# A change to a kernel

A Trainium2 kernel in raw Bass. Each change is traced through the code before it is run; then its result is given, and at the end why.

## The inputs

From the reference program:

~~~python
kernel_name = 'mk_vit_tower_d1_tok_img768_r4_45f281'
~~~

The reference program's inputs, by name, type and shape:

~~~text
x: float32 [32, 3, 64, 64]
L0_tok_W: float32 [192, 768]
L0_tok_b: float32 [192]
L0_attn_W_in: float32 [192, 768]
L0_attn_b_in: float32 [768]
L0_attn_conv_w: float32 [384, 1, 4]
L0_attn_conv_b: float32 [384]
L0_attn_W_x: float32 [384, 32]
L0_attn_b_x: float32 [32]
L0_attn_W_dt: float32 [384, 384]
L0_attn_b_dt: float32 [384]
L0_attn_W_out: float32 [384, 192]
L0_attn_b_out: float32 [192]
L0_ffn_ln1_w: float32 [192]
L0_ffn_ln1_b: float32 [192]
L0_ffn_ln2_w: float32 [192]
L0_ffn_ln2_b: float32 [192]
L0_ffn_attn_qkv_w: float32 [192, 576]
L0_ffn_attn_qkv_b: float32 [576]
L0_ffn_attn_proj_w: float32 [192, 192]
L0_ffn_attn_proj_b: float32 [192]
L0_ffn_w_g: float32 [192, 8]
L0_ffn_exp_fc_w: float32 [8, 192, 768]
L0_ffn_exp_fc_b: float32 [8, 1, 768]
L0_ffn_exp_proj_w: float32 [8, 768, 192]
L0_ffn_exp_proj_b: float32 [8, 1, 192]
~~~

## The kernel

This version passes the check below. Parts that the changes do not touch are left out, as marked.

~~~python
from contextlib import ExitStack
import numpy as np
import concourse.bass as bass
from concourse import mybir
from concourse.alu_op_type import AluOpType as ALU
F32 = mybir.dt.float32
BF16 = mybir.dt.bfloat16
I32 = mybir.dt.int32
ACT = mybir.ActivationFunctionType
AX_X = mybir.AxisListType.X
P = 128
B, T = 32, 16
N = B * T
NT = N // P
BT = P // T
D = 192
HALF = D // 2
PIX = 768
KP = PIX // P
PIECES = 6
INNER = 384
KI = INNER // P
S = 8
SS = S * S
TAPS = 4
HEADS, DH = 12, 16
HH = HEADS // 2
PAIR = 2 * DH
PAIRS = HALF // PAIR
U = 2
UB, UN = B // U, N // U
UT = NT // U
IP = P // PAIR
E, TOPK = 8, 2
CAP = 160
# ... lines 36 to 38 left out
QUAD = 4
REST = CAP - P
assert REST * QUAD == P
HB = 5
F = 768
KF = F // P
J = TOPK * NT
EPS = 1e-5
NEG = -1.0e30
ZERO = 256
WIN = INNER + S
PP_BIN, PP_CW, PP_CB, PP_FCB = 0, KI, KI + KI * TAPS, 2 * KI + KI * TAPS
PP_W = PP_FCB + E * KF
QP_L1W, QP_L1B, QP_L2W, QP_L2B, QP_QB, QP_KB, QP_W = 0, 2, 4, 6, 8, 10, 12
SP_DT, SP_C, SP_Z, SP_W = 0, 1, 2, 3
C_ID, C_TRI, C_ONE = 0, P, 2 * P
C_CM = 3 * P
C_TOKEN = C_CM + T
C_SLOT = C_TOKEN + NT * E * 3
C_BF = C_SLOT + CAP
C_HM = C_BF
C_BM = C_HM + 2
C_CHOICE = C_BM + 2
C_HALF = C_CHOICE + J * E
C_HOLE = C_HALF + NT
C_NHOLE = C_HOLE + E + E // QUAD
C_W = C_NHOLE + E + E // QUAD
PARTS = 3
NOWHERE = 1000.0
OUTPUTS = []
for e in range(E):
    OUTPUTS.append((e, e))
    if e % QUAD == QUAD - 1:
        OUTPUTS.append((e - QUAD + 1, e))
SENT = len(OUTPUTS) - 2
WARM = (6, 20, 4, 8, 2, 20, 4, 12, 6, 3, 7, 4, 6, 6, 0)
IDLE0, IDLE1 = (5, 19, 27), (0, 7, 15, 23, 27)
O_BANK = ((7, 0, 3, 4), (1, 2, 5, 6))
H2_BANK = (5, 6, 7, 0)
PT_BANK = (5, 6, 6, 5)
X1_BANK = (7, 0, 3, 4)
def constants():
    c = np.zeros((P, C_W), np.float32)
    p = np.arange(P)
    c[:, C_ID:C_ID + P] = np.eye(P)
# ... lines 84 to 94 left out
    c[:, C_CHOICE:C_CHOICE + J * E] = np.tile(np.arange(E), J)
# ... lines 96 to 100 left out
def vit_block(nc, patches, tok_w, w_in, w_z, w_state, w_out, qkv_w, proj_w, gate_w, fc_w, pj_w,
              pp, qp, sp_par, rows, pj_b, consts, out):
    ctx = ExitStack()
    with ctx:
        def sb(name, shape, dt=F32):
            return ctx.enter_context(nc.sbuf_tensor(name, shape, dt))
        def sem(name):
            return ctx.enter_context(nc.semaphore(name))
        choice_out = nc.dram_tensor("choice_out", (J * P + SENT * P, D), F32).ap()
        bank = [ctx.enter_context(nc.psum_tensor(f"bank{i}", [P, 512], F32)) for i in range(8)]
        cst = sb("cst", [P, C_W])
        cstb = sb("cstb", [P, C_BF], BF16)
        ppt = sb("ppt", [P, PP_W])
        qpt = sb("qpt", [HALF, QP_W])
# ... lines 115 to 119 left out
        win = sb("win", [HALF, 2, INNER])
# ... lines 121 to 123 left out
        qkvw = sb("qkvw", [HALF, 2, 3 * D])
# ... lines 125 to 130 left out
        h2 = sb("h2", [P, NT, D])
        xh = sb("xh", [P, NT, D])
        xp = sb("xp", [P, NT, D])
        x1 = sb("x1", [P, NT, D])
        st = sb("st", [P, NT, 6])
        mv = sb("mv", [P, NT, 2])
        ve = sb("ve", [P, 2 * NT])
        rstd = sb("rstd", [P, 2 * NT])
        xT = sb("xT", [HALF, 2, N])
# ... lines 140 to 190 left out
        ident = cst[:, C_ID:C_ID + P]
# ... lines 192 to 201 left out
        tok_acc, ln_T, xz_acc, st_acc, ssm_acc, qk_acc, v_acc, s_acc, p_T, o_acc, x1_acc = (sem(n) for n in (
            "tok_acc", "ln_T", "xz_acc", "st_acc", "ssm_acc", "qk_acc", "v_acc", "s_acc", "p_T", "o_acc", "x1_acc"))
        lg_acc, pos_acc, xb_acc, fc_acc, pj_acc = (sem(n) for n in ("lg_acc", "pos_acc", "xb_acc", "fc_acc", "pj_acc"))
        ln_ready, xT_act, xT_dve, conv_in, conv_out, xc_ready, small_ready = (sem(n) for n in (
            "ln_ready", "xT_act", "xT_dve", "conv_in", "conv_out", "xc_ready", "small_ready"))
# ... lines 207 to 211 left out
        xpb_ready, h2_ready, base_ready, gap_ready, wgt_ready, hotb_ready, put_ready, oh_ready = (sem(n) for n in (
            "xpb_ready", "h2_ready", "base_ready", "gap_ready", "wgt_ready", "hotb_ready", "put_ready",
            "oh_ready"))
# ... lines 215 to 221 left out
        x1_ready, put_sum, stats_ready = sem("x1_ready"), sem("put_sum"), sem("stats_ready")
        var_ready, rstd_ready = sem("var_ready"), sem("rstd_ready")
        def pT(t):
            return bank[PT_BANK[t]][:, 0:D].rearrange("p (h q) -> p h q", h=HEADS)
        block = ctx.enter_context(nc.Block())
        @block.sync
        def _(sync):
            for i in range(PIECES):
                k = slice(i * KP // PIECES, (i + 1) * KP // PIECES)
                sync.dma_start(pat[:, k, :], patches[:, k, :]).then_inc(in_tok[i], 16)
            sync.dma_start(win[:], w_in).then_inc(in_ssm, 16)
            sync.dma_start(winz[:], w_z).then_inc(in_ssm, 16)
            sync.dma_start(wst[:], w_state).then_inc(in_ssm, 16)
            sync.dma_start(wout[:], w_out).then_inc(in_ssm, 16)
            sync.dma_start(qkvw[:], qkv_w).then_inc(in_attn, 16)
            sync.dma_start(projw[:], proj_w).then_inc(in_attn, 16)
            sync.dma_start(gatew[:], gate_w).then_inc(in_attn, 16)
# ... lines 239 to 254 left out
            for t in range(NT):
                sync.wait_ge(res_ready, t + 1)
                sync.dma_start(out[t * P:(t + 1) * P, :], h2[:, t, :]).then_inc(stored, 16)
            sync.wait_ge(stored, 16 * NT)
        @block.gpsimd
        def _(pool):
            steps = [0]
            def step(ins):
                steps[0] += 1
                ins.then_inc(pool_step, 1)
                pool.wait_ge(pool_step, steps[0])
            def rstd_of(n):
                pool.wait_ge(var_ready, n)
                nc.gpsimd.tensor_tensor(rstd[:, 0:NT], ve[:, 0:NT], cst[:, C_HALF:C_HALF + NT],
                                        ALU.pow).then_inc(rstd_ready, 1)
            pool.wait_ge(in_cst, 16)
            rstd_of(1)
            pool.wait_ge(in_rows, 16)
            pool.wait_ge(ln_ready, NT)
            nc.gpsimd.tensor_tensor(h[:], h[:], row[:, 1:2, :].to_broadcast([P, NT, D]), ALU.add).then_inc(hb_ready, 1)
            rstd_of(2)
            step(nc.gpsimd.tensor_tensor(rstd[:, NT:2 * NT], ve[:, NT:2 * NT], cst[:, C_HALF:C_HALF + NT], ALU.pow))
            pool.wait_ge(h2_ready, NT)
            for t in range(NT):
                ins = nc.gpsimd.tensor_scalar(xp[:, t, :], h2[:, t, :], mv[:, t, 0:1], rstd[:, NT + t:NT + t + 1],
                                              ALU.subtract, ALU.mult)
            step(ins)
            nc.gpsimd.tensor_tensor(xp[:], xp[:], row[:, 3:4, :].to_broadcast([P, NT, D]), ALU.add).then_inc(xpb_ready, 1)
            rstd_of(3)
            pool.wait_ge(part_act, 1)
            nc.gpsimd.tensor_tensor(left, xh[:], parts[:, 0, :, :], ALU.subtract).then_inc(part_pool, 1)
            pool.wait_ge(part_act, 2)
            pool.wait_ge(part_pool, 1)
            nc.gpsimd.tensor_tensor(parts[:, 2, :, :], left, parts[:, 1, :, :], ALU.subtract).then_inc(part_pool, 1)
            nc.gpsimd.tensor_tensor(h2[:], h2[:], x1[:], ALU.add).then_inc(base_ready, 1)
            pool.wait_ge(zero_rows, 16)
            for n in range(SENT):
                pool.wait_ge(put_ready, n + 1)
                pool.wait_ge(y_ready, n + 1)
                nc.gpsimd.indirect_dma_start(
                    out=choice_out, out_offset=bass.IndirectOffsetOnAxis(ap=put[:, n:n + 1], axis=0),
                    in_=y_rows[:, n, :], in_offset=None).then_inc(scattered, 16)
        @block.scalar
        def _(act):
            for i in range(PIECES):
                k = slice(i * KP // PIECES, (i + 1) * KP // PIECES)
                act.dma_start(tokw[:, k, :], tok_w[:, k, :]).then_inc(in_tok[i], 16)
            act.dma_start(cst[:], consts).then_inc(in_cst, 16)
            act.dma_start(ppt[:], pp).then_inc(in_small, 16)
            act.dma_start(qpt[:], qp).then_inc(in_small, 16)
            act.dma_start(spt[:], sp_par).then_inc(in_small, 16)
            act.dma_start(row[:], rows.partition_broadcast(P)).then_inc(in_rows, 16)
            act.wait_ge(zeros_ready, 1)
            nc.scalar.activation(sz[:, 0:1], zeros[0:SS, 0:1], ACT.Silu)
            act.wait_ge(in_cst, 16)
            nc.scalar.activation(cstb[:], cst[:, 0:C_BF], ACT.Copy).then_inc(cstb_ready, 1)
            act.wait_ge(ln_T, 1)
            nc.scalar.activation(xT[:, 0, :], bank[4][0:HALF, :], ACT.Copy).then_inc(xT_act, 1)
            act.wait_ge(bcw_ready, 1)
            for m in range(KI):
                act.wait_ge(xz_acc, m + 1)
                nc.scalar.activation(conv[:, 0, m, :], bank[(6 + m) % 8][:], ACT.Identity,
                                     bias=ppt[:, PP_BIN + m:PP_BIN + m + 1]).then_inc(conv_in, 1)
                own = PP_CW + m * TAPS + TAPS - 1
                nc.scalar.activation(conv[:, 1, m, :], bank[(6 + m) % 8][:], ACT.Identity, scale=ppt[:, own:own + 1],
                                     bias=bcw[:, m:m + 1]).then_inc(conv_in, 1)
            act.wait_ge(xz_acc, KI + 1)
            for m in range(KI):
                act.wait_ge(conv_out, m + 1)
                nc.scalar.activation(xc[:, m, :], conv[:, 1, m, :], ACT.Silu,
                                     bias=ppt[:, PP_CB + m:PP_CB + m + 1]).then_inc(xc_ready, 1)
                if m == 0:
                    nc.scalar.activation(sz[:], bank[1][0:SS, :], ACT.Silu, bias=spt[0:SS, SP_Z:SP_Z + 1]).then_inc(
                        sz_ready, 1)
            act.wait_ge(xrep_acc, 1)
            nc.scalar.activation(xrep[SS:2 * SS, :], bank[3][SS:2 * SS, :], ACT.Copy).then_inc(xrep_ready, 1)
            act.wait_ge(st_acc, 1)
            act.wait_ge(small_ready, 2)
            nc.scalar.activation(decay[:], bank[2][0:SS, :], ACT.Sigmoid, scale=-1.0, bias=ndtb[:]).then_inc(decay_ready, 1)
            for t in range(NT):
                act.wait_ge(ssm_acc, t + 1)
                act.wait_ge(stats_ready, t + 1)
                nc.scalar.activation(h2[:, t, :], bank[H2_BANK[t]][:, 0:D], ACT.Copy).then_inc(h2_ready, 1)
            act.wait_ge(ln_T, 3)
            nc.scalar.activation(xT[:, 0, :], bank[1][0:HALF, :], ACT.Identity, scale=qpt[:, QP_L1W:QP_L1W + 1],
                                 bias=qpt[:, QP_L1B:QP_L1B + 1]).then_inc(xT_act, 1)
            act.wait_ge(qk_acc, 1)
            act.wait_ge(small_ready, 2)
            for a in range(2):
                nc.scalar.activation(qx[:, 0, :, a, :], bank[3][0:HALF, :].rearrange("p (b q) -> p b q", b=B),
                                     ACT.Identity, scale=hmask[:, a:a + 1], bias=qbm[:, a:a + 1]).then_inc(qx_act, 1)
            act.wait_ge(qk_acc, 4)
            nc.scalar.activation(kT[:, 1, :], bank[6][0:HALF, :], ACT.Identity,
                                 bias=qpt[:, QP_KB + 1:QP_KB + 2]).then_inc(kT_act, 1)
            def spread_probabilities(t):
                act.wait_ge(p_T, t + 1)
                for a in range(2):
                    nc.scalar.activation(px[:, t, :, a, :], pT(t), ACT.Copy, scale=bmask[:, a:a + 1]).then_inc(
                        px_act, 1)
            def outputs_of_even_heads(u):
                act.wait_ge(o_acc, u + 1)
                for i in range(IP):
                    nc.scalar.activation(o_half[:, u, i, :], bank[O_BANK[u][i]][0:HALF, 0:P], ACT.Copy,
                                         scale=bmask[0:HALF, 0:1]).then_inc(o_ready, 1)
            act.wait_ge(shifted, 1)
            nc.scalar.activation(prob[:, 0, :], prob[:, 0, :], ACT.Exp).then_inc(exp_ready, 1)
            for t in range(NT // U):
                spread_probabilities(t)
            act.wait_ge(shifted, 2)
            nc.scalar.activation(prob[:, 1, :], prob[:, 1, :], ACT.Exp).then_inc(exp_ready, 1)
            outputs_of_even_heads(0)
            spread_probabilities(NT - 1)
            outputs_of_even_heads(1)
            act.wait_ge(ln_T, 5)
            nc.scalar.activation(xT[:, 0, :], bank[1][0:HALF, :], ACT.Identity, scale=qpt[:, QP_L2W:QP_L2W + 1],
                                 bias=qpt[:, QP_L2B:QP_L2B + 1]).then_inc(xT_act, 1)
            act.wait_ge(ln_ready, 3 * NT)
            nc.scalar.activation(parts[:, 0, :, :], xh[:], ACT.Copy).then_inc(part_act, 1)
            act.wait_ge(part_pool, 1)
            nc.scalar.activation(parts[:, 1, :, :], left, ACT.Copy).then_inc(part_act, 1)
            act.wait_ge(gap_ready, 1)
            for k in range(TOPK):
                nc.scalar.activation(wgt[:, k * NT:(k + 1) * NT], gap[:], ACT.Sigmoid,
                                     scale=(1.0, -1.0)[k]).then_inc(wgt_ready, 1)
            for e in range(E):
                for m in range(2):
# ... lines 381 to 385 left out
                    for n in range(KF // 2):
                        f = m * KF // 2 + n
                        nc.scalar.activation(
                            hid[:, e % HB, f, :], bank[2 * (e % 2) + m][:, n * CAP:(n + 1) * CAP], ACT.Gelu,
                            bias=ppt[:, PP_FCB + e * KF + f:PP_FCB + e * KF + f + 1]).then_inc(hid_ready, 1)
        @block.tensor
        def _(pe):
            mm = nc.tensor.matmul
            def keep_warm(to, n):
                for _ in range(n):
                    mm(to[:], zeros_b[:, 0:P], zeros_b[:], start=True, stop=True)
            def transpose_halves(to, src, signal, ready):
                for c in range(2):
                    for t in range(NT):
                        if c == 0:
                            ready(t)
                        ins = nc.tensor.transpose(to[c][0:HALF, t * P:(t + 1) * P], src[:, t, c * HALF:(c + 1) * HALF],
                                                  ident)
                    ins.then_inc(signal, 1)
            def normalised(n):
                return lambda t: pe.wait_ge(ln_ready, n * NT + t + 1)
            pe.wait_ge(zeros_ready, 1)
            keep_warm(bank[7], WARM[0])
            for i in range(PIECES - 2):
                pe.wait_ge(in_tok[i], 32)
                for t in range(NT):
                    mm(bank[t][:, 0:D], pat[:, i, t * P:(t + 1) * P], tokw[:, i, :], start=(i == 0), stop=False)
            pe.wait_ge(in_tok[PIECES - 2], 32)
            pe.wait_ge(in_tok[PIECES - 1], 32)
            for t in range(NT):
                for i in (PIECES - 2, PIECES - 1):
                    ins = mm(bank[t][:, 0:D], pat[:, i, t * P:(t + 1) * P], tokw[:, i, :],
                             start=False, stop=(i == PIECES - 1))
                ins.then_inc(tok_acc, 1)
            pe.wait_ge(in_cst, 16)
            keep_warm(bank[7], WARM[1])
            transpose_halves((bank[4], bank[5]), xh, ln_T, normalised(0))
            pe.wait_ge(in_ssm, 64)
            keep_warm(bank[3], WARM[2])
            pe.wait_ge(xT_act, 1)
            pe.wait_ge(xT_dve, 1)
            for m in range(KI):
                for c in range(2):
                    ins = mm(bank[(6 + m) % 8][:], win[:, c, m * P:(m + 1) * P], xT[:, c, :], start=(c == 0), stop=(c == 1))
                ins.then_inc(xz_acc, 1)
            for c in range(2):
                ins = mm(bank[1][0:SS, :], winz[:, c, :], xT[:, c, :], start=(c == 0), stop=(c == 1))
            ins.then_inc(xz_acc, 1)
            keep_warm(bank[3], WARM[3])
            for k in range(KI):
# ... lines 436 to 442 left out
                if k in (0, KI - 1):
                    ins.then_inc((xrep_acc, None, c_acc)[k], 1)
            pe.wait_ge(hb_ready, 1)
            for t in range(NT):
                mm(bank[H2_BANK[t]][:, 0:D], ident, h[:, t, :], start=True, stop=False)
            keep_warm(bank[1], WARM[4])
            pe.wait_ge(g_ready, 1)
            for t in range(NT):
                mm(bank[H2_BANK[t]][:, 0:D], cz[:, t * P:(t + 1) * P], wout[:], start=False, stop=True).then_inc(ssm_acc, 1)
            keep_warm(bank[3], WARM[5])
            transpose_halves((bank[1], bank[2]), xh, ln_T, normalised(1))
            keep_warm(bank[3], WARM[6])
            pe.wait_ge(in_attn, 48)
            pe.wait_ge(xT_act, 2)
            pe.wait_ge(xT_dve, 2)
            def query_or_key(kind, c, k):
                at = kind * D + c * HALF
                ins = mm(bank[3 + 2 * kind + c][0:HALF, :], qkvw[:, k, at:at + HALF], xT[:, k, :],
                         start=(k == 0), stop=(k == 1))
                if k == 1:
                    ins.then_inc(qk_acc, 1)
            def values(t):
                for k in range(2):
                    ins = mm(bank[(7, 0)[t // 2]][:, (t % 2) * D:(t % 2 + 1) * D], xT[:, k, t * P:(t + 1) * P],
                             qkvw[:, k, 2 * D:3 * D], start=(k == 0), stop=(k == 1))
                ins.then_inc(v_acc, 1)
            def scores(c, b):
                u, at = b // UB, c * UN + b % UB * T
                for i in range(PAIRS):
                    r = slice(i * PAIR, (i + 1) * PAIR)
                    ins = mm(bank[1 + u][r, at:at + T], qx[r, c, b, :, :].rearrange("p h q -> p (h q)"),
                             kT[r, c, b * T:(b + 1) * T], start=False, stop=(c == 1 and b % UB == UB - 1),
                             skip_group_check=True, tile_position=(i * PAIR, i * PAIR))
                if c == 1 and b % UB == UB - 1:
                    ins.then_inc(s_acc, 1)
            for kind in range(2):
                for k in range(2):
                    query_or_key(kind, 0, k)
            pe.wait_ge(cstb_ready, 1)
            for u in range(U):
                mm(bank[1 + u][0:HALF, :], cstb[0:HALF, C_ID:C_ID + HALF],
                   cstb[0:HALF, C_CM:C_CM + T].unsqueeze(1).to_broadcast([HALF, B, T]), start=True, stop=False,
                   skip_group_check=True)
            values(0)
# ... lines 487 to 503 left out
            def transpose_probabilities(u):
                pe.wait_ge(prob_ready, u + 1)
                for t in range(u * UT, (u + 1) * UT):
                    for c in range(2):
                        at = c * UN + t % UT * P
                        ins = nc.tensor.transpose(bank[PT_BANK[t]][:, c * HALF:(c + 1) * HALF], prob[:, u, at:at + P],
                                                  ident[0:HALF, 0:HALF])
                    ins.then_inc(p_T, 1)
            def attend(u):
                for t in range(u * UT, (u + 1) * UT):
                    if t == NT - 2:
                        pe.wait_ge(px_dve, 1)
                    else:
                        pe.wait_ge(px_act, 2 * min(t + 1, NT - 1))
                for t in range(u * UT, (u + 1) * UT):
                    for pair in range(HEADS // 2):
                        c, g = pair // PAIRS, pair % PAIRS
                        for i in range(IP):
                            r = slice(i * PAIR, (i + 1) * PAIR)
                            if (pair, i) == (HEADS // 4, 0):
                                keep_warm(bank[(6, 3)[u]], WARM[14])
                            ins = mm(bank[O_BANK[u][i]][g * PAIR:(g + 1) * PAIR, 0:2 * P].rearrange(
                                         "p (h k n) -> p h k n", h=2, k=2 * UT)[:, :, t % UT * 2 + c, :],
                                     v[r, t, pair * PAIR:(pair + 1) * PAIR],
                                     px[r, t, 2 * pair:2 * pair + 2, :, :].rearrange("p h a q -> p h (a q)"),
                                     start=True, stop=True, tile_position=(i * PAIR, g * PAIR))
                ins.then_inc(o_acc, 1)
            def project_attention(u):
                pe.wait_ge(oT_ready, IP * (u + 1))
                for t in range(u * UT, (u + 1) * UT):
                    for k in range(2):
                        ins = mm(bank[X1_BANK[t]][:, 0:D], oT[:, 2 * t + k, :, :].rearrange("p i n -> p (i n)"), projw[:, k, :],
                                 start=(k == 0), stop=(k == 1))
                    ins.then_inc(x1_acc, 1)
# ... lines 538 to 542 left out
            keep_warm(bank[6], WARM[12])
            transpose_probabilities(1)
            project_attention(0)
            keep_warm(bank[1], WARM[13])
            attend(1)
            project_attention(1)
            keep_warm(bank[5], WARM[7])
            transpose_halves((bank[1], bank[2]), xh, ln_T, normalised(2))
            pe.wait_ge(xT_act, 3)
            pe.wait_ge(xT_dve, 3)
            for t in range(NT):
                for k in range(2):
                    for j in range(QUAD):
                        at = t * P + j * REST
                        ins = mm(bank[3][j * REST:(j + 1) * REST, t * E:(t + 1) * E], xT[:, k, at:at + REST],
                                 gatew[:, k, :], start=(k == 0), stop=(k == 1), tile_position=(0, j * REST))
            ins.then_inc(lg_acc, 1)
            keep_warm(bank[4], WARM[8])
# ... lines 561 to 602 left out
            def hidden(e):
                pe.wait_ge(xbT_ready, 2 * (e + 1))
                pe.wait_ge(in_fc[e], 16)
                if e >= 2:
                    pe.wait_ge(hid_ready, KF * (e - 1))
                for f in range(KF):
                    to = bank[2 * (e % 2) + f // (KF // 2)][:, f % (KF // 2) * CAP:(f % (KF // 2) + 1) * CAP]
                    for c in range(2):
                        ins = mm(to, fcw[:, e, c, f * P:(f + 1) * P], xbT[:, e % 2, c, :], start=(c == 0), stop=(c == 1))
                    if f % (KF // 2) == KF // 2 - 1:
                        ins.then_inc(fc_acc, 1)
# ... lines 614 to 650 left out
        def _(dve):
            V = nc.vector
            steps, sums = [0], [0]
            def step(ins):
                steps[0] += 1
                ins.then_inc(dve_step, 1)
                dve.wait_ge(dve_step, steps[0])
            norms = [0]
            def layer_norm(src, to, both=False, added=None, summed=None, copied=None):
                for t in range(NT):
                    if added:
                        added(t)
                    ins = V.bn_stats(st[:, t, :], summed(t) if summed else src[:, t, :])
                    if summed:
                        ins.then_inc(stats_ready, 1)
                if not summed:
                    step(ins)
                else:
                    dve.wait_ge(stats_ready, NT)
                for t in range(NT):
                    ins = V.bn_aggr(mv[:, t, :], st[:, t, :])
                step(ins)
                if both:
                    V.tensor_scalar(ve[:, 0:NT], mv[:, :, 1], 1.0 + EPS, EPS * EPS, ALU.mult, ALU.add)
                    V.tensor_scalar(ve[:, NT:2 * NT], mv[:, :, 1], EPS, None, ALU.add).then_inc(var_ready, 1)
                else:
                    V.tensor_scalar(ve[:, 0:NT], mv[:, :, 1], EPS, None, ALU.add).then_inc(var_ready, 1)
                norms[0] += 1
                if copied:
                    copied()
                dve.wait_ge(rstd_ready, norms[0])
                for t in range(NT):
                    V.tensor_scalar(to[:, t, :], src[:, t, :], mv[:, t, 0:1], rstd[:, t:t + 1],
                                    ALU.subtract, ALU.mult).then_inc(ln_ready, 1)
            V.memset(zeros[:], 0.0).then_inc(zeros_ready, 1)
            dve.wait_ge(in_rows, 16)
            def add_b(t):
                dve.wait_ge(tok_acc, t + 1)
                V.tensor_tensor(h[:, t, :], bank[t][:, 0:D], row[:, 0, :], ALU.add).then_inc(h_ready, 1)
                dve.wait_ge(h_ready, t + 1)
            layer_norm(h, xh, added=add_b)
            dve.wait_ge(in_small, 48)
            dve.wait_ge(in_cst, 16)
            V.tensor_scalar(ndtb[:], spt[0:SS, SP_DT:SP_DT + 1], -1.0, None, ALU.mult).then_inc(small_ready, 1)
            cw = ppt[:, PP_CW:PP_CW + KI * TAPS].rearrange("p (m s) -> p m s", m=KI)[:, :, TAPS - 1]
            V.tensor_tensor(bcw[:], ppt[:, PP_BIN:PP_BIN + KI], cw, ALU.mult).then_inc(bcw_ready, 1)
            dve.wait_ge(ln_T, 2)
            V.tensor_copy(xT[:, 1, :], bank[5][0:HALF, :]).then_inc(xT_dve, 1)
            V.tensor_scalar(qbm[:], hmask, qpt[:, QP_QB:QP_QB + 1], None, ALU.mult).then_inc(small_ready, 1)
            for m in range(KI):
                dve.wait_ge(conv_in, 2 * (m + 1))
                tap = PP_CW + m * TAPS
                xv = conv[:, 0, m, :].rearrange("p (b t) -> p b t", b=B)
                sv = conv[:, 1, m, :].rearrange("p (b t) -> p b t", b=B)
# ... lines 705 to 715 left out
            step(V.memset(decay[:].rearrange("p (b t) -> p b t", b=B)[:, :, 0:1], 0.0))
            step(V.tensor_tensor_scan(hs, decay[:], bx[:], 0.0, ALU.mult, ALU.add))
            dve.wait_ge(c_acc, 1)
            dve.wait_ge(sz_ready, 1)
            step(V.scalar_tensor_tensor(cz[:], bank[3][0:SS, :], spt[0:SS, SP_C:SP_C + 1], sz[:], ALU.add, ALU.mult))
            V.tensor_tensor(cz[:], hs, cz[:], ALU.mult).then_inc(g_ready, 1)
            layer_norm(h2, xh, both=True, added=lambda t: dve.wait_ge(ssm_acc, t + 1),
                       summed=lambda t: bank[H2_BANK[t]][:, 0:D], copied=lambda: dve.wait_ge(h2_ready, NT))
            dve.wait_ge(ln_T, 4)
            V.tensor_scalar(xT[:, 1, :], bank[2][0:HALF, :], qpt[:, QP_L1W + 1:QP_L1W + 2], qpt[:, QP_L1B + 1:QP_L1B + 2],
                            ALU.mult, ALU.add).then_inc(xT_dve, 1)
            dve.wait_ge(qk_acc, 2)
            V.tensor_scalar(kT[:, 0, :], bank[5][0:HALF, :], qpt[:, QP_KB:QP_KB + 1], None, ALU.add).then_inc(kT_dve, 1)
            dve.wait_ge(qk_acc, 3)
            for a in range(2):
                V.tensor_scalar(qx[:, 1, :, a, :], bank[4][0:HALF, :].rearrange("p (b q) -> p b q", b=B),
                                qpt[:, QP_QB + 1:QP_QB + 2], hmask[:, a:a + 1], ALU.add, ALU.mult).then_inc(qx_dve, 1)
            def copy_values(g):
                dve.wait_ge(v_acc, 2 * g + 2)
                V.tensor_tensor(v[:, 2 * g:2 * g + 2, :], bank[(7, 0)[g]][:, 0:2 * D].rearrange(
                    "p (t d) -> p t d", t=2), row[:, 2:3, :].to_broadcast([P, 2, D]), ALU.add).then_inc(v_ready, 1)
            def shift(u):
                dve.wait_ge(s_acc, u + 1)
                scores = bank[1 + u][0:HALF, :].rearrange("p (b k) -> p b k", k=T)
                step(V.tensor_reduce(top_score[:], scores, AX_X, ALU.max))
                V.tensor_tensor(prob[:, u, :].rearrange("p (b k) -> p b k", k=T), scores,
                                top_score[:].unsqueeze(2).to_broadcast([HALF, 2 * UB, T]), ALU.subtract).then_inc(
                                    shifted, 1)
            def normalise(u):
                dve.wait_ge(exp_ready, u + 1)
                weights = prob[:, u, :].rearrange("p (b k) -> p b k", k=T)
                step(V.tensor_reduce(total[:, u, :], weights, AX_X, ALU.add))
                step(V.reciprocal(total[:, u, :], total[:, u, :]))
                V.tensor_tensor(weights, weights, total[:, u, :].unsqueeze(2).to_broadcast([HALF, 2 * UB, T]),
                                ALU.mult).then_inc(prob_ready, 1)
            def outputs_of_odd_heads(u):
                for i in range(IP):
                    dve.wait_ge(o_ready, IP * u + i + 1)
                    V.scalar_tensor_tensor(oT[:, u * 2 * UT:(u + 1) * 2 * UT, i, :],
                                           bank[O_BANK[u][i]][0:HALF, P:2 * P].rearrange("p (k n) -> p k n", k=2 * UT),
                                           bmask[0:HALF, 1:2],
                                           o_half[:, u, i, :].rearrange("p (k n) -> p k n", k=2 * UT), ALU.mult, ALU.add).then_inc(oT_ready, 1)
            copy_values(0)
            shift(0)
# ... lines 760 to 764 left out
            dve.wait_ge(p_T, NT - 1)
            V.tensor_tensor(px[:, NT - 2, :, :, :],
                            pT(NT - 2).unsqueeze(2).to_broadcast([P, HEADS, 2, T]),
                            bmask.unsqueeze(1).unsqueeze(3).to_broadcast([P, HEADS, 2, T]), ALU.mult).then_inc(px_dve, 1)
            dve.wait_ge(xpb_ready, 1)
            def add_attention(t):
                if t == UT:
                    outputs_of_odd_heads(1)
                dve.wait_ge(x1_acc, t + 1)
                V.tensor_tensor(x1[:, t, :], bank[X1_BANK[t]][:, 0:D], xp[:, t, :], ALU.add).then_inc(x1_ready, 1)
                dve.wait_ge(x1_ready, t + 1)
            layer_norm(x1, xh, added=add_attention)
            dve.wait_ge(ln_T, 6)
            V.tensor_scalar(xT[:, 1, :], bank[2][0:HALF, :], qpt[:, QP_L2W + 1:QP_L2W + 2], qpt[:, QP_L2B + 1:QP_L2B + 2],
                            ALU.mult, ALU.add).then_inc(xT_dve, 1)
            dve.wait_ge(lg_acc, 1)
            for t in range(NT):
                ins = V.max(top[:, t, :], bank[3][:, t * E:(t + 1) * E])
            step(ins)
            for t in range(NT):
                ins = V.max_index(chosen[:, t, :], top[:, t, :], bank[3][:, t * E:(t + 1) * E])
# ... lines 786 to 790 left out
            ins.then_inc(hotb_ready, 1)
            V.tensor_tensor(gap[:], top[:, :, 0], top[:, :, 1], ALU.subtract).then_inc(gap_ready, 1)
            dve.wait_ge(hotb_ready, 1)
            V.scalar_tensor_tensor(token[:, :, :, 2], hotb[:, NT:J, :], float(N), token[:, :, :, 2],
                                   ALU.mult, ALU.add).then_inc(token_ready, 1)
            step(V.tensor_tensor(miss[:], hotb[:, 0:NT, :], hotb[:, NT:J, :], ALU.add))
            step(V.tensor_scalar(miss[:], miss[:], -NOWHERE, NOWHERE, ALU.mult, ALU.add))
# ... lines 798 to 801 left out
            def one_hot(e):
                if e >= 2:
                    dve.wait_ge(xb_acc, e - 1)
                for t in range(NT):
                    V.tensor_scalar(oh[:, e % 2, t, :], cstb[:, C_SLOT:C_SLOT + CAP], place[:, t, e:e + 1], None,
                                    ALU.is_equal).then_inc(oh_ready, 1)
            def affine(e):
                dve.wait_ge(xb_acc, e + 1)
                if e >= 2:
                    dve.wait_ge(fc_acc, 2 * (e - 1))
                for c in range(2):
                    V.tensor_scalar(xbT[:, e % 2, c, :], bank[5 + e % 2][0:HALF, c * CAP:(c + 1) * CAP],
                                    qpt[:, QP_L2W + c:QP_L2W + c + 1], qpt[:, QP_L2B + c:QP_L2B + c + 1],
                                    ALU.mult, ALU.add).then_inc(xbT_ready, 1)
            def rows_of_slots(e):
                j = e % QUAD
                to = bank[5 + e % 2]
                for n, r, at in ((OUTPUTS.index((e, e)), slice(0, P), 2 * CAP),
                                 (OUTPUTS.index((e - j, e - j + QUAD - 1)), slice(j * REST, (j + 1) * REST), 2 * CAP + 4)):
                    if n >= SENT:
                        V.tensor_reduce(slot_share[r, n - SENT:n - SENT + 1],
                                        to[r, at + 8:at + 8 + PARTS], AX_X, ALU.add)
                    V.tensor_copy(row_of[r, n, 0:3], to[r, at:at + 3]).then_inc(put_sum, 1)
                    sums[0] += 1
                    dve.wait_ge(put_sum, sums[0])
# ... lines 827 to 837 left out
            def slots_by_token(n):
                step(V.tensor_scalar(row_of[:, SENT + n, 0:1], slot_token[:, n:n + 1], float(N), -float(N),
                                     ALU.is_ge, ALU.mult))
                step(V.tensor_tensor(slot_token[:, n:n + 1], slot_token[:, n:n + 1], row_of[:, SENT + n, 0:1], ALU.add))
                for t in range(NT):
                    ins = V.tensor_scalar(in_tile[:, n, t:t + 1], slot_token[:, n:n + 1], -float(t * P), None, ALU.add)
                step(ins)
                for t in range(NT):
                    ins = V.tensor_scalar(comb[:, n, t * P:(t + 1) * P], cst[:, C_SLOT:C_SLOT + P], in_tile[:, n, t:t + 1],
                                          slot_share[:, n:n + 1], ALU.is_equal, ALU.mult)
                ins.then_inc(comb_ready, 1)
            def split_shares():
                dve.wait_ge(wgt_ready, 2)
                for k, to in enumerate((share, share2)):
                    ins = V.tensor_tensor(to[:], hotb[:, k * NT:(k + 1) * NT, E - QUAD:E],
                                          wgt[:, k * NT:(k + 1) * NT].unsqueeze(2).to_broadcast([P, NT, QUAD]), ALU.mult)
                step(ins)
                step(V.tensor_tensor(share[:], share[:], share2[:], ALU.add))
                for part in range(PARTS - 1):
                    step(V.tensor_copy(share_part[:, part, :, :], share[:]))
                    step(V.tensor_tensor(share[:], share[:], share_part[:, part, :, :], ALU.subtract))
                V.tensor_copy(share_part[:, PARTS - 1, :, :], share[:]).then_inc(share_ready, 1)
            def outputs(n):
                dve.wait_ge(pj_acc, n + 1)
                first_e, last_e = OUTPUTS[n]
                own = first_e if first_e == last_e else E + first_e // QUAD
                V.tensor_tensor(y_rows[:, n, :], bank[(4, 7)[n % 2]][:, 0:D], pjb[:, own, :], ALU.add).then_inc(y_ready, 1)
# ... lines 865 to 889 left out
            def add_choice(k, t):
                if k == 0:
                    dve.wait_ge(gathered[t], 16)
                else:
                    dve.wait_ge(choice_added, t + 1)
                V.scalar_tensor_tensor(h2[:, t, :], got[:, k * NT + t, :], wgt[:, k * NT + t:k * NT + t + 1], h2[:, t, :],
                                       ALU.mult, ALU.add).then_inc(choice_added, 1)
            for t in range(NT):
                add_choice(0, t)
# ... lines 899 to 903 left out
            for t in range(NT):
                dve.wait_ge(choice_added, NT + t + 1)
                dve.wait_ge(comb_acc, t + 1)
                V.tensor_tensor(h2[:, t, :], bank[t][:, 0:D], h2[:, t, :], ALU.add).then_inc(res_ready, 1)
def kernel(x, L0_tok_W, L0_tok_b, L0_attn_W_in, L0_attn_b_in, L0_attn_conv_w, L0_attn_conv_b, L0_attn_W_x,
           L0_attn_b_x, L0_attn_W_dt, L0_attn_b_dt, L0_attn_W_out, L0_attn_b_out, L0_ffn_ln1_w, L0_ffn_ln1_b,
# ... lines 910 to 914 left out
    def a(v):
        return np.asarray(v)
    def halves(w):
        return a(w).reshape(2, HALF, -1).transpose(1, 0, 2)
    def chunks(w):
        w = a(w)
        return w.reshape(w.shape[0] // P, P, -1).transpose(1, 0, 2)
    def by_j(w):
        return np.tile(w, S)
    def by_i(w):
        return np.repeat(w, S, axis=-1)
# ... lines 926 to 963 left out
    for name, v in data.items():
        v = np.ascontiguousarray(v)
        arrays[f"in_{name}"] = v
        args.append(nc.dram_tensor(f"in_{name}", v.shape, mybir.dt.from_np(v.dtype), kind="ExternalInput").ap())
    args.append(nc.dram_tensor("out_0_dram", (N, D), F32, kind="ExternalOutput").ap())
# ... lines 969 to 972 left out
~~~

## The check

Each version is built for the chip and then run in the instruction-level simulator with its race detector on. The run must end, and the outputs must be finite and agree with the reference within bounds. A version can fail by a data race, a semaphore race, a deadlock, NaN or inf, wrong values, a read of memory that it has not written, or a refusal by the build. The simulator fills memory that was never written with NaN and refuses most reads of bytes that still belong to an earlier tile.

## Change 1, to the kernel above

~~~diff
--- before.py
+++ after.py
@@ -71,9 +71,10 @@
     if e % QUAD == QUAD - 1:
         OUTPUTS.append((e - QUAD + 1, e))
 SENT = len(OUTPUTS) - 2
-WARM = (6, 20, 4, 8, 2, 20, 4, 12, 6, 3, 7, 4, 6, 6, 0)
+WARM = (6, 20, 4, 8, 2, 20, 4, 12, 6, 3, 7, 4, 6, 6, 0, 2, 2, 2)
 IDLE0, IDLE1 = (5, 19, 27), (0, 7, 15, 23, 27)
 O_BANK = ((7, 0, 3, 4), (1, 2, 5, 6))
+T_BANK = (((4, 5), (2, 3)), ((1, 2), (7, 0)), ((1, 2), (5, 6)))
 H2_BANK = (5, 6, 7, 0)
 PT_BANK = (5, 6, 6, 5)
 X1_BANK = (7, 0, 3, 4)
@@ -264,15 +265,16 @@
                 ins.then_inc(pool_step, 1)
                 pool.wait_ge(pool_step, steps[0])
             def rstd_of(n):
-                pool.wait_ge(var_ready, n)
-                nc.gpsimd.tensor_tensor(rstd[:, 0:NT], ve[:, 0:NT], cst[:, C_HALF:C_HALF + NT],
-                                        ALU.pow).then_inc(rstd_ready, 1)
+                for u in range(U):
+                    pool.wait_ge(var_ready, U * n + u + 1)
+                    nc.gpsimd.tensor_tensor(rstd[:, u * UT:(u + 1) * UT], ve[:, u * UT:(u + 1) * UT],
+                                            cst[:, C_HALF:C_HALF + UT], ALU.pow).then_inc(rstd_ready, 1)
             pool.wait_ge(in_cst, 16)
-            rstd_of(1)
+            rstd_of(0)
             pool.wait_ge(in_rows, 16)
             pool.wait_ge(ln_ready, NT)
             nc.gpsimd.tensor_tensor(h[:], h[:], row[:, 1:2, :].to_broadcast([P, NT, D]), ALU.add).then_inc(hb_ready, 1)
-            rstd_of(2)
+            rstd_of(1)
             step(nc.gpsimd.tensor_tensor(rstd[:, NT:2 * NT], ve[:, NT:2 * NT], cst[:, C_HALF:C_HALF + NT], ALU.pow))
             pool.wait_ge(h2_ready, NT)
             for t in range(NT):
@@ -280,7 +282,7 @@
                                               ALU.subtract, ALU.mult)
             step(ins)
             nc.gpsimd.tensor_tensor(xp[:], xp[:], row[:, 3:4, :].to_broadcast([P, NT, D]), ALU.add).then_inc(xpb_ready, 1)
-            rstd_of(3)
+            rstd_of(2)
             pool.wait_ge(part_act, 1)
             nc.gpsimd.tensor_tensor(left, xh[:], parts[:, 0, :, :], ALU.subtract).then_inc(part_pool, 1)
             pool.wait_ge(part_act, 2)
@@ -308,8 +310,10 @@
             nc.scalar.activation(sz[:, 0:1], zeros[0:SS, 0:1], ACT.Silu)
             act.wait_ge(in_cst, 16)
             nc.scalar.activation(cstb[:], cst[:, 0:C_BF], ACT.Copy).then_inc(cstb_ready, 1)
-            act.wait_ge(ln_T, 1)
-            nc.scalar.activation(xT[:, 0, :], bank[4][0:HALF, :], ACT.Copy).then_inc(xT_act, 1)
+            for u in range(U):
+                act.wait_ge(ln_T, 2 * u + 1)
+                nc.scalar.activation(xT[:, 0, u * UN:(u + 1) * UN], bank[T_BANK[0][u][0]][0:HALF, 0:UN],
+                                     ACT.Copy).then_inc(xT_act, 1)
             act.wait_ge(bcw_ready, 1)
             for m in range(KI):
                 act.wait_ge(xz_acc, m + 1)
@@ -333,11 +337,13 @@
             nc.scalar.activation(decay[:], bank[2][0:SS, :], ACT.Sigmoid, scale=-1.0, bias=ndtb[:]).then_inc(decay_ready, 1)
             for t in range(NT):
                 act.wait_ge(ssm_acc, t + 1)
-                act.wait_ge(stats_ready, t + 1)
+                act.wait_ge(stats_ready, NT + t + 1)
                 nc.scalar.activation(h2[:, t, :], bank[H2_BANK[t]][:, 0:D], ACT.Copy).then_inc(h2_ready, 1)
-            act.wait_ge(ln_T, 3)
-            nc.scalar.activation(xT[:, 0, :], bank[1][0:HALF, :], ACT.Identity, scale=qpt[:, QP_L1W:QP_L1W + 1],
-                                 bias=qpt[:, QP_L1B:QP_L1B + 1]).then_inc(xT_act, 1)
+            for u in range(U):
+                act.wait_ge(ln_T, 4 + 2 * u + 1)
+                nc.scalar.activation(xT[:, 0, u * UN:(u + 1) * UN], bank[T_BANK[1][u][0]][0:HALF, 0:UN], ACT.Identity,
+                                     scale=qpt[:, QP_L1W:QP_L1W + 1],
+                                     bias=qpt[:, QP_L1B:QP_L1B + 1]).then_inc(xT_act, 1)
             act.wait_ge(qk_acc, 1)
             act.wait_ge(small_ready, 2)
             for a in range(2):
@@ -365,9 +371,11 @@
             outputs_of_even_heads(0)
             spread_probabilities(NT - 1)
             outputs_of_even_heads(1)
-            act.wait_ge(ln_T, 5)
-            nc.scalar.activation(xT[:, 0, :], bank[1][0:HALF, :], ACT.Identity, scale=qpt[:, QP_L2W:QP_L2W + 1],
-                                 bias=qpt[:, QP_L2B:QP_L2B + 1]).then_inc(xT_act, 1)
+            for u in range(U):
+                act.wait_ge(ln_T, 8 + 2 * u + 1)
+                nc.scalar.activation(xT[:, 0, u * UN:(u + 1) * UN], bank[T_BANK[2][u][0]][0:HALF, 0:UN], ACT.Identity,
+                                     scale=qpt[:, QP_L2W:QP_L2W + 1],
+                                     bias=qpt[:, QP_L2B:QP_L2B + 1]).then_inc(xT_act, 1)
             act.wait_ge(ln_ready, 3 * NT)
             nc.scalar.activation(parts[:, 0, :, :], xh[:], ACT.Copy).then_inc(part_act, 1)
             act.wait_ge(part_pool, 1)
@@ -394,16 +402,21 @@
             def keep_warm(to, n):
                 for _ in range(n):
                     mm(to[:], zeros_b[:, 0:P], zeros_b[:], start=True, stop=True)
-            def transpose_halves(to, src, signal, ready):
-                for c in range(2):
-                    for t in range(NT):
-                        if c == 0:
-                            ready(t)
-                        ins = nc.tensor.transpose(to[c][0:HALF, t * P:(t + 1) * P], src[:, t, c * HALF:(c + 1) * HALF],
-                                                  ident)
-                    ins.then_inc(signal, 1)
-            def normalised(n):
-                return lambda t: pe.wait_ge(ln_ready, n * NT + t + 1)
+            def transpose_normalised(n, idle):
+                for u in range(U):
+                    if u == 1:
+                        keep_warm(bank[T_BANK[n][u][0]], idle)
+                    for c in range(2):
+                        for i in range(UT):
+                            t = u * UT + i
+                            if c == 0:
+                                pe.wait_ge(ln_ready, n * NT + t + 1)
+                            ins = nc.tensor.transpose(bank[T_BANK[n][u][c]][0:HALF, i * P:(i + 1) * P],
+                                                      xh[:, t, c * HALF:(c + 1) * HALF], ident)
+                        ins.then_inc(ln_T, 1)
+            def input_ready(n, u):
+                pe.wait_ge(xT_act, U * n + u + 1)
+                pe.wait_ge(xT_dve, U * n + u + 1)
             pe.wait_ge(zeros_ready, 1)
             keep_warm(bank[7], WARM[0])
             for i in range(PIECES - 2):
@@ -419,14 +432,17 @@
                 ins.then_inc(tok_acc, 1)
             pe.wait_ge(in_cst, 16)
             keep_warm(bank[7], WARM[1])
-            transpose_halves((bank[4], bank[5]), xh, ln_T, normalised(0))
+            transpose_normalised(0, WARM[15])
             pe.wait_ge(in_ssm, 64)
-            keep_warm(bank[3], WARM[2])
-            pe.wait_ge(xT_act, 1)
-            pe.wait_ge(xT_dve, 1)
+            keep_warm(bank[7], WARM[2])
             for m in range(KI):
-                for c in range(2):
-                    ins = mm(bank[(6 + m) % 8][:], win[:, c, m * P:(m + 1) * P], xT[:, c, :], start=(c == 0), stop=(c == 1))
+                for u in range(U):
+                    n = slice(u * UN, (u + 1) * UN)
+                    if m == 0:
+                        input_ready(0, u)
+                    for c in range(2):
+                        ins = mm(bank[(6 + m) % 8][:, n], win[:, c, m * P:(m + 1) * P], xT[:, c, n], start=(c == 0),
+                                 stop=(c == 1))
                 ins.then_inc(xz_acc, 1)
             for c in range(2):
                 ins = mm(bank[1][0:SS, :], winz[:, c, :], xT[:, c, :], start=(c == 0), stop=(c == 1))
@@ -450,16 +466,15 @@
             for t in range(NT):
                 mm(bank[H2_BANK[t]][:, 0:D], cz[:, t * P:(t + 1) * P], wout[:], start=False, stop=True).then_inc(ssm_acc, 1)
             keep_warm(bank[3], WARM[5])
-            transpose_halves((bank[1], bank[2]), xh, ln_T, normalised(1))
+            transpose_normalised(1, WARM[16])
             keep_warm(bank[3], WARM[6])
             pe.wait_ge(in_attn, 48)
-            pe.wait_ge(xT_act, 2)
-            pe.wait_ge(xT_dve, 2)
-            def query_or_key(kind, c, k):
-                at = kind * D + c * HALF
-                ins = mm(bank[3 + 2 * kind + c][0:HALF, :], qkvw[:, k, at:at + HALF], xT[:, k, :],
-                         start=(k == 0), stop=(k == 1))
-                if k == 1:
+            def query_or_key(kind, c, u):
+                at, n = kind * D + c * HALF, slice(u * UN, (u + 1) * UN)
+                for k in range(2):
+                    ins = mm(bank[3 + 2 * kind + c][0:HALF, n], qkvw[:, k, at:at + HALF], xT[:, k, n],
+                             start=(k == 0), stop=(k == 1))
+                if u == U - 1:
                     ins.then_inc(qk_acc, 1)
             def values(t):
                 for k in range(2):
@@ -476,8 +491,10 @@
                 if c == 1 and b % UB == UB - 1:
                     ins.then_inc(s_acc, 1)
             for kind in range(2):
-                for k in range(2):
-                    query_or_key(kind, 0, k)
+                for u in range(U):
+                    if kind == 0:
+                        input_ready(1, u)
+                    query_or_key(kind, 0, u)
             pe.wait_ge(cstb_ready, 1)
             for u in range(U):
                 mm(bank[1 + u][0:HALF, :], cstb[0:HALF, C_ID:C_ID + HALF],
@@ -546,11 +563,11 @@
             keep_warm(bank[1], WARM[13])
             attend(1)
             project_attention(1)
-            keep_warm(bank[5], WARM[7])
-            transpose_halves((bank[1], bank[2]), xh, ln_T, normalised(2))
-            pe.wait_ge(xT_act, 3)
-            pe.wait_ge(xT_dve, 3)
-            for t in range(NT):
+            keep_warm(bank[1], WARM[7])
+            transpose_normalised(2, WARM[17])
+            for t in range(NT):
+                if t % UT == 0:
+                    input_ready(2, t // UT)
                 for k in range(2):
                     for j in range(QUAD):
                         at = t * P + j * REST
@@ -655,47 +672,64 @@
                 steps[0] += 1
                 ins.then_inc(dve_step, 1)
                 dve.wait_ge(dve_step, steps[0])
-            norms = [0]
-            def layer_norm(src, to, both=False, added=None, summed=None, copied=None):
-                for t in range(NT):
-                    if added:
+            def layer_norm(n, src, added, summed=None, affine=None, first_early=False):
+                def statistics(u):
+                    g = slice(u * UT, (u + 1) * UT)
+                    for t in range(u * UT, (u + 1) * UT):
                         added(t)
-                    ins = V.bn_stats(st[:, t, :], summed(t) if summed else src[:, t, :])
+                        ins = V.bn_stats(st[:, t, :], summed(t) if summed else src[:, t, :])
+                        ins.then_inc(stats_ready, 1)
+                    dve.wait_ge(stats_ready, n * NT + (u + 1) * UT)
+                    for t in range(u * UT, (u + 1) * UT):
+                        ins = V.bn_aggr(mv[:, t, :], st[:, t, :])
+                    step(ins)
                     if summed:
-                        ins.then_inc(stats_ready, 1)
-                if not summed:
-                    step(ins)
+                        V.tensor_scalar(ve[:, NT + u * UT:NT + (u + 1) * UT], mv[:, g, 1], EPS, None, ALU.add)
+                        V.tensor_scalar(ve[:, g], mv[:, g, 1], 1.0 + EPS, EPS * EPS, ALU.mult,
+                                        ALU.add).then_inc(var_ready, 1)
+                    else:
+                        V.tensor_scalar(ve[:, g], mv[:, g, 1], EPS, None, ALU.add).then_inc(var_ready, 1)
+                def normalised(u):
+                    dve.wait_ge(rstd_ready, U * n + u + 1)
+                    if summed:
+                        dve.wait_ge(h2_ready, (u + 1) * UT)
+                    for t in range(u * UT, (u + 1) * UT):
+                        V.tensor_scalar(xh[:, t, :], src[:, t, :], mv[:, t, 0:1], rstd[:, t:t + 1],
+                                        ALU.subtract, ALU.mult).then_inc(ln_ready, 1)
+                def transposed(u):
+                    dve.wait_ge(ln_T, 2 * (U * n + u) + 2)
+                    to, at = xT[:, 1, u * UN:(u + 1) * UN], bank[T_BANK[n][u][1]][0:HALF, 0:UN]
+                    if affine is None:
+                        V.tensor_copy(to, at).then_inc(xT_dve, 1)
+                    else:
+                        V.tensor_scalar(to, at, qpt[:, affine[0] + 1:affine[0] + 2], qpt[:, affine[1] + 1:affine[1] + 2],
+                                        ALU.mult, ALU.add).then_inc(xT_dve, 1)
+                statistics(0)
+                if first_early:
+                    outputs_of_odd_heads(1)
+                    normalised(0)
+                    statistics(1)
+                    transposed(0)
                 else:
-                    dve.wait_ge(stats_ready, NT)
-                for t in range(NT):
-                    ins = V.bn_aggr(mv[:, t, :], st[:, t, :])
-                step(ins)
-                if both:
-                    V.tensor_scalar(ve[:, 0:NT], mv[:, :, 1], 1.0 + EPS, EPS * EPS, ALU.mult, ALU.add)
-                    V.tensor_scalar(ve[:, NT:2 * NT], mv[:, :, 1], EPS, None, ALU.add).then_inc(var_ready, 1)
-                else:
-                    V.tensor_scalar(ve[:, 0:NT], mv[:, :, 1], EPS, None, ALU.add).then_inc(var_ready, 1)
-                norms[0] += 1
-                if copied:
-                    copied()
-                dve.wait_ge(rstd_ready, norms[0])
-                for t in range(NT):
-                    V.tensor_scalar(to[:, t, :], src[:, t, :], mv[:, t, 0:1], rstd[:, t:t + 1],
-                                    ALU.subtract, ALU.mult).then_inc(ln_ready, 1)
+                    statistics(1)
+                    normalised(0)
+                normalised(1)
+                if not first_early:
+                    transposed(0)
+                return transposed
             V.memset(zeros[:], 0.0).then_inc(zeros_ready, 1)
             dve.wait_ge(in_rows, 16)
             def add_b(t):
                 dve.wait_ge(tok_acc, t + 1)
                 V.tensor_tensor(h[:, t, :], bank[t][:, 0:D], row[:, 0, :], ALU.add).then_inc(h_ready, 1)
                 dve.wait_ge(h_ready, t + 1)
-            layer_norm(h, xh, added=add_b)
+            last_transposed = layer_norm(0, h, add_b)
             dve.wait_ge(in_small, 48)
             dve.wait_ge(in_cst, 16)
             V.tensor_scalar(ndtb[:], spt[0:SS, SP_DT:SP_DT + 1], -1.0, None, ALU.mult).then_inc(small_ready, 1)
             cw = ppt[:, PP_CW:PP_CW + KI * TAPS].rearrange("p (m s) -> p m s", m=KI)[:, :, TAPS - 1]
             V.tensor_tensor(bcw[:], ppt[:, PP_BIN:PP_BIN + KI], cw, ALU.mult).then_inc(bcw_ready, 1)
-            dve.wait_ge(ln_T, 2)
-            V.tensor_copy(xT[:, 1, :], bank[5][0:HALF, :]).then_inc(xT_dve, 1)
+            last_transposed(1)
             V.tensor_scalar(qbm[:], hmask, qpt[:, QP_QB:QP_QB + 1], None, ALU.mult).then_inc(small_ready, 1)
             for m in range(KI):
                 dve.wait_ge(conv_in, 2 * (m + 1))
@@ -719,11 +753,8 @@
             dve.wait_ge(sz_ready, 1)
             step(V.scalar_tensor_tensor(cz[:], bank[3][0:SS, :], spt[0:SS, SP_C:SP_C + 1], sz[:], ALU.add, ALU.mult))
             V.tensor_tensor(cz[:], hs, cz[:], ALU.mult).then_inc(g_ready, 1)
-            layer_norm(h2, xh, both=True, added=lambda t: dve.wait_ge(ssm_acc, t + 1),
-                       summed=lambda t: bank[H2_BANK[t]][:, 0:D], copied=lambda: dve.wait_ge(h2_ready, NT))
-            dve.wait_ge(ln_T, 4)
-            V.tensor_scalar(xT[:, 1, :], bank[2][0:HALF, :], qpt[:, QP_L1W + 1:QP_L1W + 2], qpt[:, QP_L1B + 1:QP_L1B + 2],
-                            ALU.mult, ALU.add).then_inc(xT_dve, 1)
+            layer_norm(1, h2, lambda t: dve.wait_ge(ssm_acc, t + 1), lambda t: bank[H2_BANK[t]][:, 0:D],
+                       (QP_L1W, QP_L1B))(1)
             dve.wait_ge(qk_acc, 2)
             V.tensor_scalar(kT[:, 0, :], bank[5][0:HALF, :], qpt[:, QP_KB:QP_KB + 1], None, ALU.add).then_inc(kT_dve, 1)
             dve.wait_ge(qk_acc, 3)
@@ -768,15 +799,10 @@
                             bmask.unsqueeze(1).unsqueeze(3).to_broadcast([P, HEADS, 2, T]), ALU.mult).then_inc(px_dve, 1)
             dve.wait_ge(xpb_ready, 1)
             def add_attention(t):
-                if t == UT:
-                    outputs_of_odd_heads(1)
                 dve.wait_ge(x1_acc, t + 1)
                 V.tensor_tensor(x1[:, t, :], bank[X1_BANK[t]][:, 0:D], xp[:, t, :], ALU.add).then_inc(x1_ready, 1)
                 dve.wait_ge(x1_ready, t + 1)
-            layer_norm(x1, xh, added=add_attention)
-            dve.wait_ge(ln_T, 6)
-            V.tensor_scalar(xT[:, 1, :], bank[2][0:HALF, :], qpt[:, QP_L2W + 1:QP_L2W + 2], qpt[:, QP_L2B + 1:QP_L2B + 2],
-                            ALU.mult, ALU.add).then_inc(xT_dve, 1)
+            layer_norm(2, x1, add_attention, None, (QP_L2W, QP_L2B), True)(1)
             dve.wait_ge(lg_acc, 1)
             for t in range(NT):
                 ins = V.max(top[:, t, :], bank[3][:, t * E:(t + 1) * E])
~~~

### Trace

1. Hunks in order.
   - Constants: WARM gains entries 15 to 17 (each 2). T_BANK is new: norm 0 ((4,5),(2,3)), norm 1 ((1,2),(7,0)), norm 2 ((1,2),(5,6)).
   - Pool: `rstd_of(n)` becomes two halves; var_ready and rstd_ready now count two per norm.
   - ACT: the three xT copies become halves from T_BANK; the stats_ready wait becomes `NT + t + 1`.
   - PE: `transpose_normalised` and `input_ready` are new. The WARM[2] target moves from bank 3 to 7 and WARM[7] from bank 5 to 1. The xz and query/key matmuls run over column halves.
   - DVE: `layer_norm` is rewritten as statistics / normalised / transposed per half. `copied` (h2_ready at NT) becomes h2_ready at `(u + 1) * UT`.

2. Semaphore totals. U=2, UT=2, NT=4, UN=256. var_ready: two increments per norm, so the pool waits 1,2 / 3,4 / 5,6. rstd_ready: the pool gives 2 per norm and the DVE waits `U * n + u + 1`, the same values. stats_ready now rises in every norm, so norm 1 covers 5 to 8, and ACT waits 5 to 8. ln_T rises four per norm: ACT waits 1,3 / 5,7 / 9,11 and the DVE 2,4 / 6,8 / 10,12. Each has one producing engine, and counts agree.

3. Can `ve[:, NT:...]`, which signals nothing itself, be read early? The increment sits on the following DVE instruction. The Trainium skill states strict FIFO for VectorE, and a next op starts only after the earlier pipe drains unless it is not held; that leaves a margin to check. Both halves' writes precede var_ready 4, and the pool reads the upper half in `step(...)` only after the wait for 4 and another pool instruction. For u=1 the unsignalled write stands directly before the signalled one on the same in-order queue, with matching start quadrant and two-column size, so it finishes first.

4. Norm 0 banks. Tokens accumulate in banks 0 to 3. Does u=1 overwrite banks 2,3 before add_b reads them? `normalised(0)` is issued after `statistics(1)`, which has waited h_ready 4. PE's `keep_warm(bank[2])` stands behind transposes waiting on ln_ready 1 and 2. So DVE's reads are complete. Next, WARM[2] into bank 7 meets no reader, while bank 3 may still be being read by `transposed(1)`. The later `keep_warm(bank[3], WARM[3])` stands behind `input_ready(0, 1)`, that is xT_act 2 and xT_dve 2.

5. xz in halves: bank 6 gets columns 0:256 with start then stop, then 256:512 with start. The second start clears has_written bits over the whole bank, as the Trainium skill says, but the first half's group is finished and its data stays. ACT reads after xz_acc 1, which comes after both halves. The same holds for query/key in banks 3 and 5. Calls for c=1 lie in left-out lines and are not judged.

6. Norm 0 circular waits. DVE: normalised(0), normalised(1), then ln_T 2; PE needs ln_ready 1,2 for u=0 and 3,4 for u=1, all given first. ACT waits ln_T 3 and then bcw_ready, which the DVE gives before its ln_T 4 wait. No cycle.

7. Norm 1, banks. H2_BANK is (5,6,7,0): ACT copies h2 tiles 2 and 3 out of banks 7 and 0. T_BANK[1][1] is (7,0). What orders ACT's reads before PE's new writes there? The removed `copied=lambda: dve.wait_ge(h2_ready, NT)` made every ln_ready of norm 1 follow all four ACT copies. The replacement is `dve.wait_ge(h2_ready, (u + 1) * UT)`.
   - u=0: DVE waits rstd_ready 3 and h2_ready 2, then raises ln_ready to 5 and 6.
   - u=1: DVE waits rstd_ready 4 and h2_ready 4, then raises 7 and 8.
   
8. PE for norm 1: u=0, c=0 waits ln_ready 5 and 6 and transposes into bank 1; c=1 transposes into bank 2. Then `if u == 1: keep_warm(bank[T_BANK[n][u][0]], idle)` writes bank 7 with WARM[16] = 2 matmuls, all 128 partitions and 512 columns. Only after that come the waits for ln_ready 7 and 8. So the keep_warm follows h2_ready 2, not 3.

9. Could another chain order ACT's copy of tile 2? That copy is `nc.scalar.activation(h2[:, 2, :], bank[7][:, 0:D], ...)`, after ssm_acc 3 and stats_ready 7, signalling h2_ready 3. DVE waits stats_ready 8, but that says only that its own reads are done. rstd_ready 3 comes from the pool after var_ready 3; the pool's h2_ready wait comes after rstd_of(1) and gates only xp and what the pool issues behind it. PE's earlier waits (g_ready, hb_ready) predate the copy. No path from h2_ready 3 reaches the keep_warm. Hence bank 7 has an ACT read and PE writes with nothing between them. If the copy is late, the writes also put zeros over the columns it reads, and the Trainium skill says that TensorE writing a bank and quadrant while ScalarE reads it is a collision.

10. The transposes into banks 7 and 0 themselves wait ln_ready 7, which follows h2_ready 4, so only the warm matmuls are exposed. Bank 0 is not touched earlier.

11. Norm 2: the u=1 keep_warm goes to bank 5, an O_BANK[1] bank. `project_attention(1)` earlier on PE waits oT_ready 8, and each of those DVE reads follows o_ready from ACT. Bank 1 for WARM[7] stands behind the same wait. Closed.

12. Norm 2 ordering: statistics(0) needs x1_acc 1,2; odd heads(1) raises oT_ready to 8, freeing project_attention(1); normalised(0) frees u=0; statistics(1) needs x1_acc 3,4, already reachable; transposed(0) waits ln_T 10, which needs ln_ready 10. No cycle. mv is rewritten only after xpb_ready. The gate logits in bank 3 overwrite x1 tile 2 after PE's ln_ready 12 wait, past DVE's read.

13. Weighing: counts, the other banks and the waiting order hold. The one fault is norm 1's keep_warm into bank 7 against ACT's copy of h2 tile 2; the missing order exists on every schedule, even if ACT usually finishes first. The detector should report unordered accesses to bank 7, ahead of any value comparison. The forecast is a data race.

Verdict before the run: it fails with a data race (chance of passing: 6 in 100).

### Result

The version failed with a data race.

~~~text
PsumBankConflict: PSUM bank conflict (core 0): PE WRITE(bank7) and the earlier Activation READ(bank7) both use PSUM bank 7, partitions 0-31, and nothing orders them: the earlier instruction is Activation instruction #30 and engine PE is only synchronized with Activation instructions through #29.
Prior Instruction I-232 : ACT Activation wait:S[stats_ready]>=7 out=[dt.float32@h2_set+384:[[768, 128], [1, 192]]] in=[dt.float32@bank7_set:[[512, 128], [1, 192]], 0, 1, 0] func=ActivationFunctionType.Copy  update:S[h2_ready]++1
Current Instruction I-502 :  PE Matmult out=[dt.float32@bank7_set:[[512, 128], [1, 512]]] in=[dt.bfloat16@zeros_set:[[512, 128], [1, 512]], dt.bfloat16@zeros_set:[[512, 128], [1, 128]]] start_tensor_calc=True stop_tensor_calc=True tile_size=(128, 128) tile_position=(0, 0) 
~~~

## Trying a fix

Step 9 found this fault: I-502 is norm 1's bank 7 warm matmul, I-232 is ACT's copy of tile 2, and #29 is the tile 1 copy. A target without readers is needed; bank 3, already warmed there, avoids delaying the matmuls behind `h2_ready`.

~~~diff
--- before.py
+++ after.py
@@ -406,5 +406,5 @@
                 for u in range(U):
                     if u == 1:
-                        keep_warm(bank[T_BANK[n][u][0]], idle)
+                        keep_warm(bank[3 if n == 1 else T_BANK[n][u][0]], idle)
                     for c in range(2):
                         for i in range(UT):
~~~

Norm 1's extra matmuls now sit between the WARM[5] and WARM[6] matmuls into bank 3, and its last reader precedes `g_ready`. Banks 7 and 0 are first written after `ln_ready` 7, which follows `h2_ready` 4. No count changes. Norms 0 and 2 keep banks 2 and 5, whose readers are finished. The remaining risk is a second fault, likely in left-out lines that use the changed helpers or totals; a pass is expected. Chance of passing: 88 in 100.

The patched version passed the check.

The run bears out bank 3 as a target for norm 1's warm matmuls, and the check found no second fault behind them; the patched version was not run on a chip. The patch cures the fault and adds no wait, so the transposes still start per half. It gives up only the single target rule, since norm 1 now names its warm bank apart from `T_BANK`.

## Why change 1 failed

Two engines that use one PSUM bank and quadrant need an order between them. The message applies that rule, and the Trainium skill's PSUM page agrees. Before the change, `copied=lambda: dve.wait_ge(h2_ready, NT)` put all four ACT copies ahead of every `ln_ready` of that norm, and no warm matmul stood between the transposes.

On a chip, by that page, an overlap raises PSUM_COLLISION and spoils the read; zeros written first would also be copied into h2. A chip run whose copy finishes early would escape.

The trace in hindsight. The forecast was right. Steps 8 and 9 decided it: the warm matmuls follow `h2_ready` 2, and no chain from the third copy reaches PE.

Step 3 is right that for u=1 the unsignalled write `ve[:, NT + u * UT:NT + (u + 1) * UT]` has two columns, but matching quadrant and size give no completion order. Its "so it finishes first" leans on the held-instruction rule, where equal quadrants mean that the next instruction is not held, which is no promise that the earlier one has completed. The patched version passes with those lines.

Step 5 left the c=1 query/key calls unjudged, as they are not printed. Steps 4, 6, 11 and 12 fit the passing run, in which norms 0 and 2 still warm banks 2 and 5.

To carry over. When a wait for all tiles is split into waits per half, check each PE write issued between the halves, warm-up matmuls included, against another engine's reads or writes of that PSUM bank and quadrant that only the second half's wait covers.
